# Pacing of the embedding-row gathers on the GpSimd queue

A Trainium2 kernel in raw Bass, reviewed for correctness before it was run.

## The reference

~~~python
import numpy as np
import jax
import jax.numpy as jnp
def _softmax(x, axis=-1):
    return jax.nn.softmax(x, axis=axis)
def _gelu(x):
    return jax.nn.gelu(x, approximate=True)
def _silu(x):
    return jax.nn.silu(x)
def _sigmoid(x):
    return jax.nn.sigmoid(x)
def _layernorm(x, axis=-1, eps=1e-05):
    m = jnp.mean(x, axis=axis, keepdims=True)
    v = jnp.var(x, axis=axis, keepdims=True)
    return (x - m) / jnp.sqrt(v + eps)
def _scatter_add(tgt, idx, src, axis=0):
    return tgt.at[idx].add(src)
def _segment_sum(src, seg, n):
    return jax.ops.segment_sum(src, seg, n)
kernel_name = 'mk_dlrm_tower_d1_rec_r8_1a3c7e'
def setup_inputs(seed: int=0):
    np.random.seed(seed)
    _w = jnp.asarray
    def _rec_inputs():
        import jax
        import jax.numpy as jnp
        _tk = jax.random.key(seed)
        dense_ctx = jax.random.normal(jax.random.fold_in(_tk, 190), (1024, 16), jnp.float32)
        ids = jnp.stack([jax.random.randint(jax.random.fold_in(_tk, 200 + f), (1024,), 0, v, jnp.int32) for f, v in enumerate([12500, 1000, 1250, 12500, 1250, 1250, 125000, 1250, 1250, 1250, 1250, 1250, 1250, 125000, 12500, 1250, 125000, 1250, 1250, 1000, 12500, 12500, 12500, 1000, 1250, 1250, 12500, 1000, 1000, 1000, 1250, 1250])], axis=1)
        tbl_0 = 0.05 * jax.random.normal(jax.random.fold_in(_tk, 500 + 0), (12500, 64), jnp.float32)
        tbl_1 = 0.05 * jax.random.normal(jax.random.fold_in(_tk, 500 + 1), (1000, 64), jnp.float32)
        tbl_2 = 0.05 * jax.random.normal(jax.random.fold_in(_tk, 500 + 2), (1250, 64), jnp.float32)
        tbl_3 = 0.05 * jax.random.normal(jax.random.fold_in(_tk, 500 + 3), (12500, 64), jnp.float32)
        tbl_4 = 0.05 * jax.random.normal(jax.random.fold_in(_tk, 500 + 4), (1250, 64), jnp.float32)
        tbl_5 = 0.05 * jax.random.normal(jax.random.fold_in(_tk, 500 + 5), (1250, 64), jnp.float32)
        tbl_6 = 0.05 * jax.random.normal(jax.random.fold_in(_tk, 500 + 6), (125000, 64), jnp.float32)
        tbl_7 = 0.05 * jax.random.normal(jax.random.fold_in(_tk, 500 + 7), (1250, 64), jnp.float32)
        tbl_8 = 0.05 * jax.random.normal(jax.random.fold_in(_tk, 500 + 8), (1250, 64), jnp.float32)
        tbl_9 = 0.05 * jax.random.normal(jax.random.fold_in(_tk, 500 + 9), (1250, 64), jnp.float32)
        tbl_10 = 0.05 * jax.random.normal(jax.random.fold_in(_tk, 500 + 10), (1250, 64), jnp.float32)
        tbl_11 = 0.05 * jax.random.normal(jax.random.fold_in(_tk, 500 + 11), (1250, 64), jnp.float32)
        tbl_12 = 0.05 * jax.random.normal(jax.random.fold_in(_tk, 500 + 12), (1250, 64), jnp.float32)
        tbl_13 = 0.05 * jax.random.normal(jax.random.fold_in(_tk, 500 + 13), (125000, 64), jnp.float32)
        tbl_14 = 0.05 * jax.random.normal(jax.random.fold_in(_tk, 500 + 14), (12500, 64), jnp.float32)
        tbl_15 = 0.05 * jax.random.normal(jax.random.fold_in(_tk, 500 + 15), (1250, 64), jnp.float32)
        tbl_16 = 0.05 * jax.random.normal(jax.random.fold_in(_tk, 500 + 16), (125000, 64), jnp.float32)
        tbl_17 = 0.05 * jax.random.normal(jax.random.fold_in(_tk, 500 + 17), (1250, 64), jnp.float32)
        tbl_18 = 0.05 * jax.random.normal(jax.random.fold_in(_tk, 500 + 18), (1250, 64), jnp.float32)
        tbl_19 = 0.05 * jax.random.normal(jax.random.fold_in(_tk, 500 + 19), (1000, 64), jnp.float32)
        tbl_20 = 0.05 * jax.random.normal(jax.random.fold_in(_tk, 500 + 20), (12500, 64), jnp.float32)
        tbl_21 = 0.05 * jax.random.normal(jax.random.fold_in(_tk, 500 + 21), (12500, 64), jnp.float32)
        tbl_22 = 0.05 * jax.random.normal(jax.random.fold_in(_tk, 500 + 22), (12500, 64), jnp.float32)
        tbl_23 = 0.05 * jax.random.normal(jax.random.fold_in(_tk, 500 + 23), (1000, 64), jnp.float32)
        tbl_24 = 0.05 * jax.random.normal(jax.random.fold_in(_tk, 500 + 24), (1250, 64), jnp.float32)
        tbl_25 = 0.05 * jax.random.normal(jax.random.fold_in(_tk, 500 + 25), (1250, 64), jnp.float32)
        tbl_26 = 0.05 * jax.random.normal(jax.random.fold_in(_tk, 500 + 26), (12500, 64), jnp.float32)
        tbl_27 = 0.05 * jax.random.normal(jax.random.fold_in(_tk, 500 + 27), (1000, 64), jnp.float32)
        tbl_28 = 0.05 * jax.random.normal(jax.random.fold_in(_tk, 500 + 28), (1000, 64), jnp.float32)
        tbl_29 = 0.05 * jax.random.normal(jax.random.fold_in(_tk, 500 + 29), (1000, 64), jnp.float32)
        tbl_30 = 0.05 * jax.random.normal(jax.random.fold_in(_tk, 500 + 30), (1250, 64), jnp.float32)
        tbl_31 = 0.05 * jax.random.normal(jax.random.fold_in(_tk, 500 + 31), (1250, 64), jnp.float32)
        _rk = jax.random.fold_in(_tk, 7)
        W_top1 = 0.0441942 * jax.random.normal(jax.random.fold_in(_tk, 801), (512, 512), jnp.float32)
        W_top2 = 0.0441942 * jax.random.normal(jax.random.fold_in(_tk, 802), (512, 256), jnp.float32)
        W_top3 = 0.0625 * jax.random.normal(jax.random.fold_in(_tk, 803), (256, 1), jnp.float32)
        b_top1 = jnp.zeros((512,), jnp.float32)
        b_top2 = jnp.zeros((256,), jnp.float32)
        return (dense_ctx, ids, tbl_0, tbl_1, tbl_2, tbl_3, tbl_4, tbl_5, tbl_6, tbl_7, tbl_8, tbl_9, tbl_10, tbl_11, tbl_12, tbl_13, tbl_14, tbl_15, tbl_16, tbl_17, tbl_18, tbl_19, tbl_20, tbl_21, tbl_22, tbl_23, tbl_24, tbl_25, tbl_26, tbl_27, tbl_28, tbl_29, tbl_30, tbl_31, W_top1, b_top1, W_top2, b_top2, W_top3)
    dense_ctx, ids, tbl_0, tbl_1, tbl_2, tbl_3, tbl_4, tbl_5, tbl_6, tbl_7, tbl_8, tbl_9, tbl_10, tbl_11, tbl_12, tbl_13, tbl_14, tbl_15, tbl_16, tbl_17, tbl_18, tbl_19, tbl_20, tbl_21, tbl_22, tbl_23, tbl_24, tbl_25, tbl_26, tbl_27, tbl_28, tbl_29, tbl_30, tbl_31, W_top1, b_top1, W_top2, b_top2, W_top3 = _rec_inputs()
    def _L0_rec_setup():
        import jax, jax.numpy as jnp
        import numpy as np
        FIELDS = 32
        EMBED = 64
        PAIRS = FIELDS * (FIELDS - 1) // 2
        BATCH = 256
        key = jax.random.key(seed)
        k1, k2 = jax.random.split(key)
        x = jax.random.normal(k1, (BATCH, FIELDS, EMBED), dtype=jnp.float32)
        kernel = jax.random.normal(k2, (EMBED, PAIRS, EMBED), dtype=jnp.float32) * 0.05
        return {'x': x, 'kernel': kernel}
    _L0_rec_all = _L0_rec_setup()
    _L0_rec_in = {k: v for k, v in _L0_rec_all.items() if k in ('kernel',)}
    del _L0_rec_all
    return {'dense_ctx': dense_ctx, 'ids': ids, 'tbl_0': tbl_0, 'tbl_1': tbl_1, 'tbl_2': tbl_2, 'tbl_3': tbl_3, 'tbl_4': tbl_4, 'tbl_5': tbl_5, 'tbl_6': tbl_6, 'tbl_7': tbl_7, 'tbl_8': tbl_8, 'tbl_9': tbl_9, 'tbl_10': tbl_10, 'tbl_11': tbl_11, 'tbl_12': tbl_12, 'tbl_13': tbl_13, 'tbl_14': tbl_14, 'tbl_15': tbl_15, 'tbl_16': tbl_16, 'tbl_17': tbl_17, 'tbl_18': tbl_18, 'tbl_19': tbl_19, 'tbl_20': tbl_20, 'tbl_21': tbl_21, 'tbl_22': tbl_22, 'tbl_23': tbl_23, 'tbl_24': tbl_24, 'tbl_25': tbl_25, 'tbl_26': tbl_26, 'tbl_27': tbl_27, 'tbl_28': tbl_28, 'tbl_29': tbl_29, 'tbl_30': tbl_30, 'tbl_31': tbl_31, 'W_top1': W_top1, 'b_top1': b_top1, 'W_top2': W_top2, 'b_top2': b_top2, 'W_top3': W_top3, 'L0_rec_kernel': _L0_rec_in['kernel']}
def reference(dense_ctx, ids, tbl_0, tbl_1, tbl_2, tbl_3, tbl_4, tbl_5, tbl_6, tbl_7, tbl_8, tbl_9, tbl_10, tbl_11, tbl_12, tbl_13, tbl_14, tbl_15, tbl_16, tbl_17, tbl_18, tbl_19, tbl_20, tbl_21, tbl_22, tbl_23, tbl_24, tbl_25, tbl_26, tbl_27, tbl_28, tbl_29, tbl_30, tbl_31, W_top1, b_top1, W_top2, b_top2, W_top3, L0_rec_kernel):
    import jax
    import jax.numpy as jnp
    def _L0_rec_ref(x, kernel):
        import jax, jax.numpy as jnp
        import numpy as np
        FIELDS = 32
        EMBED = 64
        PAIRS = FIELDS * (FIELDS - 1) // 2
        BATCH = 256
        iu, ju = jnp.triu_indices(FIELDS, k=1)
        p = x[:, iu, :]
        q = x[:, ju, :]
        result = jnp.einsum('bpe,fpe,bpf->bp', p, kernel, q)
        return result
    e = jnp.stack([tbl_0[ids[:, 0]], tbl_1[ids[:, 1]], tbl_2[ids[:, 2]], tbl_3[ids[:, 3]], tbl_4[ids[:, 4]], tbl_5[ids[:, 5]], tbl_6[ids[:, 6]], tbl_7[ids[:, 7]], tbl_8[ids[:, 8]], tbl_9[ids[:, 9]], tbl_10[ids[:, 10]], tbl_11[ids[:, 11]], tbl_12[ids[:, 12]], tbl_13[ids[:, 13]], tbl_14[ids[:, 14]], tbl_15[ids[:, 15]], tbl_16[ids[:, 16]], tbl_17[ids[:, 17]], tbl_18[ids[:, 18]], tbl_19[ids[:, 19]], tbl_20[ids[:, 20]], tbl_21[ids[:, 21]], tbl_22[ids[:, 22]], tbl_23[ids[:, 23]], tbl_24[ids[:, 24]], tbl_25[ids[:, 25]], tbl_26[ids[:, 26]], tbl_27[ids[:, 27]], tbl_28[ids[:, 28]], tbl_29[ids[:, 29]], tbl_30[ids[:, 30]], tbl_31[ids[:, 31]]], axis=1)
    z = _L0_rec_ref(e, L0_rec_kernel)
    z = z.reshape(z.shape[0], -1)
    h = jnp.concatenate([z, dense_ctx], axis=1)
    h = jnp.maximum(h @ W_top1 + b_top1, 0.0)
    h = jnp.maximum(h @ W_top2 + b_top2, 0.0)
    y = h @ W_top3
    return y
_drawn_inputs = setup_inputs
def setup_inputs(seed=0):
    import zlib
    import numpy as np
    out = dict(_drawn_inputs(seed))
    spreads = {'b_top1': (0.0, 0.1), 'b_top2': (0.0, 0.1)}
    factors = {'tbl_0': 6.197,
     'tbl_1': 6.113,
     'tbl_2': 5.718,
     'tbl_3': 5.913,
     'tbl_4': 4.778,
     'tbl_5': 6.412,
     'tbl_6': 5.676,
     'tbl_7': 4.985,
     'tbl_8': 5.711,
     'tbl_9': 5.567,
     'tbl_10': 5.607,
     'tbl_11': 5.314,
     'tbl_12': 5.136,
     'tbl_13': 5.064,
     'tbl_14': 5.751,
     'tbl_15': 5.475,
     'tbl_16': 5.1,
     'tbl_17': 5.818,
     'tbl_18': 5.001,
     'tbl_19': 5.562,
     'tbl_20': 5.455,
     'tbl_21': 5.715,
     'tbl_22': 6.205,
     'tbl_23': 5.841,
     'tbl_24': 5.831,
     'tbl_25': 5.346,
     'tbl_26': 5.593,
     'tbl_27': 5.615,
     'tbl_28': 5.826,
     'tbl_29': 5.536,
     'tbl_30': 5.4,
     'tbl_31': 6.05}
    for name, (base, spread) in spreads.items():
        noise = np.random.default_rng([zlib.crc32(name.encode()), seed]).standard_normal(out[name].shape)
        drawn = base * np.exp(spread * noise) if base else spread * noise
        out[name] = jnp.asarray(drawn.astype(out[name].dtype))
    for name, factor in factors.items():
        out[name] = (out[name] * factor).astype(out[name].dtype)
    return out
~~~

## The kernel before

This version passed the check below.

~~~python
import concourse.bass as bass
from concourse import mybir
from contextlib import ExitStack
BATCH, FIELDS, EMBED, DENSE = 1024, 32, 64, 16
H1, H2 = 512, 256
P = 128
PAIRS = FIELDS * (FIELDS - 1) // 2
HALVES = 2
HB = BATCH // HALVES
BT = HB // P
PACKS = FIELDS // 2
TILE_SUMS = P // 2
ZT = H1 // P
RAW = 8
XRING = 20
TRING = 3
PRING = 10
BURST = 4
KLOADS = ((1, 3), (4, 5), (6, 7), (8, 9), (10, 11), (12, 13), (14, 15))
UNITS = [(k, m) for k in range(1, PACKS) for m in range(k + k % 2)]
NU = len(UNITS)
UNIT_COLS = [EMBED if k == m else P for k, m in UNITS]
UNIT_COL = [sum(UNIT_COLS[:u]) for u in range(NU)]
KCOLS = sum(UNIT_COLS)
SUMS = [(u, n) for u, (k, m) in enumerate(UNITS) for n in range(1 if k == m else 2)]
NS = len(SUMS)
def z_slot(s):
    return s // TILE_SUMS, s % 4, s % TILE_SUMS // 4
BURSTS = [list(range(v, v + BURST)) for v in range(0, HALVES * NU, BURST)]
NB = len(BURSTS)
def packs_due(b):
    if b >= NB:
        return []
    top = [v // NU * PACKS + UNITS[v % NU][0] for v in (BURSTS[b][0] - 1, BURSTS[b][-1]) if v >= 0]
    return list(range(top[0] + 1 if len(top) > 1 else 0, top[-1] + 1))
def phases():
    out, at, flat = [], 0, [(h, s) for h in range(HALVES) for s in range(NS)]
    for b in range(NB + 2):
        ready = min(b, NB) * BURST
        phase = []
        while at < len(flat) and flat[at][0] * NU + SUMS[flat[at][1]][0] < ready:
            phase.append(flat[at])
            at += 1
            if flat[at - 1][1] % TILE_SUMS == TILE_SUMS - 1 or flat[at - 1][1] == NS - 1:
                break
        out.append(phase)
    return out
PHASES = phases()
while not PHASES[-1]:
    PHASES.pop()
PHASES_TO = {(h, s): sum(bool(q) for q in PHASES[:b + 1]) for b, phase in enumerate(PHASES) for h, s in phase}
UNIT_SUMMED = [PHASES_TO[v // NU, max(s for s, (u, _) in enumerate(SUMS) if u == v % NU)] for v in range(HALVES * NU)]
LAST_SUM = [min(NS, (t + 1) * TILE_SUMS) - 1 for t in range(ZT)]
PIECES = 4
MLP_AFTER = {NB // 2 + 2 + piece: piece for piece in range(PIECES)}
PIECE_BANKS = (2, 2, 2, 1)
PER_HALF = sum(PIECE_BANKS)
def piece_count(h, piece):
    return h * PER_HALF + sum(PIECE_BANKS[:piece + 1])
def turns():
    out = []
    for b, burst in enumerate(BURSTS):
        out += [("unit", v) for v in burst]
        if b in MLP_AFTER:
            out.append(("piece", (0, MLP_AFTER[b])))
    return out + [("piece", (1, piece)) for piece in range(PIECES)]
TURNS = turns()
TURN_OF = {who: a for a, who in enumerate(TURNS)}
def build(nc, ids, tables, kmat, dense, w1, b1, w2, b2, w3, sel, sel_dense, ident, y):
    fp32, i32 = mybir.dt.float32, mybir.dt.int32
    ALU, ACT = mybir.AluOpType, mybir.ActivationFunctionType
    ctx = ExitStack()
    with ctx:
        def sb(name, shape, dt=fp32):
            return ctx.enter_context(nc.sbuf_tensor(name, shape, dt))
        def sem(name):
            return ctx.enter_context(nc.semaphore(name))
        ids_sb = sb("ids_sb", [P, BATCH // P, FIELDS], i32)
        ident_sb = sb("ident_sb", [P, P])
        sel_sb = sb("sel_sb", [P, 62])
        sel_dense_sb = sb("sel_dense_sb", [P, 4, 32])
        w1_sb = sb("w1_sb", [P, ZT, H1])
        w2_sb = sb("w2_sb", [P, H1 // P, H2])
        w3_sb = sb("w3_sb", [P, H2 // P])
        b1_sb = sb("b1_sb", [P, H1 // P])
        b2_sb = sb("b2_sb", [P, H2 // P])
        dense_sb = sb("dense_sb", [P, BATCH])
        k_sb = sb("k_sb", [P, KCOLS])
        raw = sb("raw", [P, RAW, BT, 2, EMBED])
        xt = sb("xt", [P, XRING, HB])
        prod = sb("prod", [P, PRING, 2, HB])
        zt = sb("zt", [P, ZT, HB])
        h1 = sb("h1", [P, H1 // P, HB])
        h2 = sb("h2", [P, H2 // P, HB])
        y_sb = sb("y_sb", [1, BATCH])
        t_ps = ctx.enter_context(nc.psum_tensor("t_ps", [P, TRING, 2, HB], fp32))
        prep_ps = ctx.enter_context(nc.psum_tensor("prep_ps", [P, HB], fp32))
        z_ps = ctx.enter_context(nc.psum_tensor("z_ps", [P, HB], fp32))
        ids_in, ident_in, sel_in, weights_in = sem("ids_in"), sem("ident_in"), sem("sel_in"), sem("weights_in")
        k_in = [sem(f"k_in{n}") for n in range(len(KLOADS))]
        gathered = [sem(f"gathered{s}") for s in range(RAW)]
        transposed, x_copied = sem("transposed"), sem("x_copied")
        t_done, prod_done, summed, z_copied = sem("t_done"), sem("prod_done"), sem("summed"), sem("z_copied")
        layer_done, layer_copied, y_stored = sem("layer_done"), sem("layer_copied"), sem("y_stored")
        block = ctx.enter_context(nc.Block())
        def half_unit(v):
            h, u = divmod(v, NU)
            k, m = UNITS[u]
            return h, u, k, m
        @block.sync
        def _(sp):
            sp.dma_start(ids_sb[:], ids).then_inc(ids_in, 16)
            sp.dma_start(ident_sb[:], ident).then_inc(ident_in, 16)
            for n, (first, last) in enumerate(KLOADS):
                us = [u for u, (k, _) in enumerate(UNITS) if first <= k <= last]
                begin, end = UNIT_COL[us[0]], UNIT_COL[us[-1]] + UNIT_COLS[us[-1]]
                sp.dma_start(k_sb[:, begin:end], kmat[:, begin:end]).then_inc(k_in[n], 16)
        @block.gpsimd
        def _(pool):
            pool.wait_ge(ids_in, 16)
            for p in range(HALVES * PACKS):
                h, k = divmod(p, PACKS)
                if p >= RAW:
                    pool.wait_ge(transposed, p - RAW + 1)
                for f in range(2):
                    for t in range(BT):
                        nc.gpsimd.indirect_dma_start(
                            raw[:, p % RAW, t, f, :], None, tables[2 * k + f],
                            bass.IndirectOffsetOnAxis(ap=ids_sb[:, h * BT + t, 2 * k + f:2 * k + f + 1], axis=0),
                        ).then_inc(gathered[p % RAW], 16)
        @block.scalar
        def _(act):
            act.dma_start(sel_sb[:], sel).then_inc(sel_in, 16)
            act.dma_start(sel_dense_sb[:], sel_dense).then_inc(sel_in, 16)
            act.dma_start(dense_sb[:], dense).then_inc(sel_in, 16)
            for dst, src in ((w1_sb, w1), (w2_sb, w2), (w3_sb, w3), (b1_sb, b1), (b2_sb, b2)):
                act.dma_start(dst[:], src).then_inc(weights_in, 16)
            def copy_x(p):
                act.wait_ge(transposed, p + 1)
                if p >= XRING:
                    act.wait_ge(prod_done, NU)
                nc.scalar.activation(xt[:, p % XRING, :], prep_ps[:], ACT.Copy).then_inc(x_copied, 1)
            def copy_z(h, t):
                act.wait_ge(summed, PHASES_TO[h, LAST_SUM[t]])
                if h:
                    act.wait_ge(layer_done, piece_count(0, 1))
                nc.scalar.activation(zt[:, t, :], z_ps[:], ACT.Copy).then_inc(z_copied, 1)
            def copy_layer(h, piece):
                slot = TURN_OF["piece", (h, piece)] % TRING
                if h == 0 and piece == 0:
                    act.wait_ge(weights_in, 80)
                for n in range(PIECE_BANKS[piece]):
                    act.wait_ge(layer_done, piece_count(h, piece) - PIECE_BANKS[piece] + n + 1)
                    if piece < 2:
                        m = 2 * piece + n
                        nc.scalar.activation(h1[:, m, :], t_ps[:, slot, n, :], ACT.Relu,
                                             bias=b1_sb[:, m:m + 1]).then_inc(layer_copied, 1)
                    elif piece == 2:
                        nc.scalar.activation(h2[:, n, :], t_ps[:, slot, n, :], ACT.Relu,
                                             bias=b2_sb[:, n:n + 1]).then_inc(layer_copied, 1)
                    else:
                        nc.scalar.activation(y_sb[:, h * HB:(h + 1) * HB], t_ps[0:1, slot, 0, :],
                                             ACT.Copy).then_inc(layer_copied, 1)
                if piece == PIECES - 1:
                    act.wait_ge(layer_copied, piece_count(h, piece))
                    act.dma_start(y[:, h * HB:(h + 1) * HB], y_sb[:, h * HB:(h + 1) * HB]).then_inc(y_stored, 16)
            for p in packs_due(0):
                copy_x(p)
            for b in range(len(PHASES)):
                if b in MLP_AFTER:
                    copy_layer(0, MLP_AFTER[b])
                for p in packs_due(b + 1):
                    copy_x(p)
                for h, s in PHASES[b]:
                    if s in LAST_SUM:
                        copy_z(h, LAST_SUM.index(s))
            for piece in range(PIECES):
                copy_layer(1, piece)
            act.wait_ge(y_stored, 16 * HALVES)
        @block.vector
        def _(dve):
            def multiply(v):
                h, u, k, m = half_unit(v)
                slot, own = TURN_OF["unit", v] % TRING, v % PRING
                here = (h * PACKS + k) % XRING
                dve.wait_ge(x_copied, h * PACKS + k + 1)
                if v >= PRING:
                    dve.wait_ge(summed, UNIT_SUMMED[v - PRING])
                dve.wait_ge(t_done, v + 1)
                if m < k:
                    nc.vector.tensor_tensor(prod[:, own], t_ps[:, slot],
                                            xt[:, here:here + 1, :].broadcast_to([P, 2, HB]),
                                            ALU.mult).then_inc(prod_done, 1)
                else:
                    before = (h * PACKS + k - 1) % XRING
                    nc.vector.tensor_tensor(prod[EMBED:P, own, 0, :], t_ps[EMBED:P, slot, 0, :],
                                            xt[EMBED:P, before, :], ALU.mult)
                    nc.vector.tensor_tensor(prod[0:EMBED, own, 0, :], t_ps[0:EMBED, slot, 1, :],
                                            xt[0:EMBED, here, :], ALU.mult).then_inc(prod_done, 1)
            for v in range(HALVES * NU):
                multiply(v)
        @block.tensor
        def _(pe):
            def take_turn(a):
                if a >= TRING:
                    kind, who = TURNS[a - TRING]
                    if kind == "unit":
                        pe.wait_ge(prod_done, who + 1)
                    else:
                        pe.wait_ge(layer_copied, piece_count(*who))
                return a % TRING
            def transform(v):
                h, u, k, m = half_unit(v)
                slot = take_turn(TURN_OF["unit", v])
                pe.wait_ge(x_copied, h * PACKS + (k if m == k else m) + 1)
                if h == 0 and any(u == UNITS.index((first, 0)) for first, _ in KLOADS):
                    pe.wait_ge(k_in[[first for first, _ in KLOADS].index(k)], 16)
                cols = slice(UNIT_COL[u], UNIT_COL[u] + UNIT_COLS[u])
                if m < k:
                    x = (h * PACKS + m) % XRING
                    nc.tensor.matmul(t_ps[:, slot, 0, :], k_sb[0:EMBED, cols], xt[0:EMBED, x, :], start=True, stop=True)
                    nc.tensor.matmul(t_ps[:, slot, 1, :], k_sb[EMBED:P, cols], xt[EMBED:P, x, :],
                                     start=True, stop=True).then_inc(t_done, 1)
                else:
                    xa, xb = ((h * PACKS + kk) % XRING for kk in (k - 1, k))
                    nc.tensor.matmul(t_ps[EMBED:P, slot, 0, :], k_sb[0:EMBED, cols], xt[0:EMBED, xa, :],
                                     start=True, stop=True)
                    nc.tensor.matmul(t_ps[0:EMBED, slot, 1, :], k_sb[EMBED:P, cols], xt[EMBED:P, xb, :],
                                     start=True, stop=True).then_inc(t_done, 1)
            def transpose_pack(p):
                pe.wait_ge(gathered[p % RAW], 128 * (p // RAW + 1))
                if p:
                    pe.wait_ge(x_copied, p)
                for t in range(BT):
                    last = nc.tensor.transpose(prep_ps[:, t * P:(t + 1) * P], raw[:, p % RAW, t, :, :], ident_sb[:])
                last.then_inc(transposed, 1)
            def feature_sums(phase):
                h, s = phase[-1]
                pe.wait_ge(prod_done, h * NU + SUMS[s][0] + 1)
                for h, s in phase:
                    u, n = SUMS[s]
                    tile, group, pos = z_slot(s)
                    if s % TILE_SUMS == 0 and h * ZT + tile:
                        pe.wait_ge(z_copied, h * ZT + tile)
                    last_tile = tile == ZT - 1
                    last = nc.tensor.matmul(z_ps[32 * group:32 * group + 32, :], sel_sb[:, 30 - 2 * pos:62 - 2 * pos],
                                            prod[:, (h * NU + u) % PRING, n, :], start=(pos == 0),
                                            stop=(pos == 15 and not last_tile))
                if s == NS - 1:
                    for group in range(4):
                        last = nc.tensor.matmul(z_ps[32 * group:32 * group + 32, :], sel_dense_sb[:, group, :],
                                                dense_sb[:, h * HB:(h + 1) * HB], start=False, stop=True)
                last.then_inc(summed, 1)
            def layer(h, piece):
                slot = take_turn(TURN_OF["piece", (h, piece)])
                if piece == 0:
                    pe.wait_ge(z_copied, (h + 1) * ZT)
                    if h == 0:
                        pe.wait_ge(weights_in, 80)
                if piece < 2:
                    for n in range(2):
                        m = 2 * piece + n
                        for t in range(ZT):
                            last = nc.tensor.matmul(t_ps[:, slot, n, :], w1_sb[:, t, m * P:(m + 1) * P], zt[:, t, :],
                                                    start=(t == 0), stop=(t == ZT - 1))
                        last.then_inc(layer_done, 1)
                elif piece == 2:
                    for n in range(2):
                        for t in range(H1 // P):
                            if n == 0:
                                pe.wait_ge(layer_copied, h * PER_HALF + t + 1)
                            last = nc.tensor.matmul(t_ps[:, slot, n, :], w2_sb[:, t, n * P:(n + 1) * P], h1[:, t, :],
                                                    start=(t == 0), stop=(t == H1 // P - 1))
                        last.then_inc(layer_done, 1)
                else:
                    for t in range(H2 // P):
                        pe.wait_ge(layer_copied, h * PER_HALF + H1 // P + t + 1)
                        last = nc.tensor.matmul(t_ps[0:1, slot, 0, :], w3_sb[:, t:t + 1], h2[:, t, :],
                                                start=(t == 0), stop=(t == H2 // P - 1))
                    last.then_inc(layer_done, 1)
            pe.wait_ge(ident_in, 16)
            for p in packs_due(0):
                transpose_pack(p)
            pe.wait_ge(sel_in, 48)
            for b in range(len(PHASES)):
                if b < NB:
                    for v in BURSTS[b]:
                        transform(v)
                if b in MLP_AFTER:
                    layer(0, MLP_AFTER[b])
                for p in packs_due(b + 1):
                    transpose_pack(p)
                if PHASES[b]:
                    feature_sums(PHASES[b])
            for piece in range(PIECES):
                layer(1, piece)
def kernel(dense_ctx, ids, W_top1, b_top1, W_top2, b_top2, W_top3, L0_rec_kernel, **tables):
    import numpy as np
    import concourse.bacc as bacc
    from concourse.bass_utils import run_bass_kernel_spmd
    def pair(i, j):
        return i * (2 * FIELDS - 1 - i) // 2 + (j - i - 1)
    k_epf = np.ascontiguousarray(np.asarray(L0_rec_kernel).transpose(2, 1, 0))
    w1 = np.asarray(W_top1)
    kmat = np.zeros((P, KCOLS), k_epf.dtype)
    w1_rows = np.zeros((ZT, P, H1), w1.dtype)
    sel = np.zeros((P, 62), np.float32)
    sel[:EMBED, 30] = 1
    sel[EMBED:, 31] = 1
    sel_dense = np.zeros((P, 4, 32), np.float32)
    for u, (k, m) in enumerate(UNITS):
        col = UNIT_COL[u]
        if m < k:
            for a in range(2):
                for c in range(2):
                    kmat[a * EMBED:(a + 1) * EMBED, col + c * EMBED:col + (c + 1) * EMBED] = \
                        k_epf[:, pair(2 * m + a, 2 * k + c)]
        else:
            kmat[:EMBED, col:col + EMBED] = k_epf[:, pair(2 * k - 2, 2 * k - 1)]
            kmat[EMBED:, col:col + EMBED] = k_epf[:, pair(2 * k, 2 * k + 1)].T
    for s, (u, n) in enumerate(SUMS):
        k, m = UNITS[u]
        tile, group, pos = z_slot(s)
        row = 32 * group + 2 * pos
        for c in range(2):
            p = pair(2 * m + n, 2 * k + c) if m < k else (pair(2 * k, 2 * k + 1), pair(2 * k - 2, 2 * k - 1))[c]
            w1_rows[tile, row + c] = w1[p]
    for d in range(DENSE):
        group, r = divmod(d, 4)
        sel_dense[d, group, 28 + r] = 1
        w1_rows[ZT - 1, 32 * group + 28 + r] = w1[PAIRS + d]
    dense = np.zeros((P, BATCH), np.asarray(dense_ctx).dtype)
    dense[:DENSE] = np.asarray(dense_ctx).T
    def tiles(a):
        a = np.asarray(a)
        return np.ascontiguousarray(a.reshape(-1, P, a.shape[1]).transpose(1, 0, 2))
    arrays = {
        "ids": np.ascontiguousarray(np.asarray(ids).reshape(BATCH // P, P, FIELDS).transpose(1, 0, 2)),
        "kmat": kmat,
        "dense": dense,
        "w1": np.ascontiguousarray(w1_rows.transpose(1, 0, 2)),
        "b1": np.ascontiguousarray(np.asarray(b_top1).reshape(-1, P).T),
        "w2": tiles(W_top2),
        "b2": np.ascontiguousarray(np.asarray(b_top2).reshape(-1, P).T),
        "w3": np.ascontiguousarray(np.asarray(W_top3).reshape(-1, P).T),
        "sel": sel,
        "sel_dense": sel_dense,
        "ident": np.eye(P, dtype=np.float32),
    }
    for f in range(FIELDS):
        arrays[f"tbl_{f}"] = np.ascontiguousarray(tables[f"tbl_{f}"])
    nc = bacc.Bacc("TRN2", target_bir_lowering=False, num_devices=1)
    aps = {n: nc.dram_tensor(n, a.shape, mybir.dt.from_np(a.dtype), kind="ExternalInput").ap()
           for n, a in arrays.items()}
    y = nc.dram_tensor("y", (1, BATCH), mybir.dt.float32, kind="ExternalOutput").ap()
    build(nc, tables=[aps.pop(f"tbl_{f}") for f in range(FIELDS)], y=y, **aps)
    r = run_bass_kernel_spmd(nc, [arrays], core_ids=[0])
    return r.results[0]["y"].reshape(BATCH, 1)
~~~

## The change

The change limits how many indirect gathers the GpSimd queue has outstanding. Before each gather after the first two, the queue waits until all but the most recent one have counted on the `gathered` semaphores, so about two are in flight at a time. Within a pack the wait uses that pack's own semaphore; the first two gathers of a pack look back at the previous pack's semaphore. The transposes still wait for a pack's full count of 128.

~~~diff
--- before.py
+++ after.py
@@ -123,8 +123,12 @@
                 if p >= RAW:
                     pool.wait_ge(transposed, p - RAW + 1)
                 for f in range(2):
                     for t in range(BT):
+                        if f * BT + t >= 2:
+                            pool.wait_ge(gathered[p % RAW], 128 * (p // RAW) + 16 * (f * BT + t - 1))
+                        elif p:
+                            pool.wait_ge(gathered[(p - 1) % RAW], 128 * ((p - 1) // RAW) + 16 * (7 + f * BT + t))
                         nc.gpsimd.indirect_dma_start(
                             raw[:, p % RAW, t, f, :], None, tables[2 * k + f],
                             bass.IndirectOffsetOnAxis(ap=ids_sb[:, h * BT + t, 2 * k + f:2 * k + f + 1], axis=0),
                         ).then_inc(gathered[p % RAW], 16)
~~~

## The check

The check is the build for the chip, then a run in the instruction-level simulator with its race detector on. The run must end, and the outputs must be finite and agree with the reference within bounds. The ways it can end:

A. it passes
B. a data race: two accesses to the same memory (SBUF, PSUM or DRAM) that nothing orders, a PSUM bank conflict among them
C. a semaphore race: a wait that different increments can meet, or an increment or clear that is not ordered with a wait and can change what the wait sees
D. deadlock or hang: instructions wait on each other for ever, whether the build finds the cycle, the simulator stops, or the run times out
E. NaN or inf turns up in an output or on the way
F. wrong values: finite, but they differ from the reference by more than the check allows
G. a read of memory that was never written or still holds another tile's data, or an access out of bounds
H. the build refuses the kernel: no space, an operand or instruction that the hardware rules do not allow, or a check of the builder such as low-precision accumulation
I. the chip stops the program with an error

## The review, before the run

Only the GpSimd stream changes. Shapes, layouts, PSUM use and numerics are those of the version that passed, so the questions are counts, deadlock, and what the new waits mean.

**Counts.** Each pack issues 2 × BT = 8 gathers, each adding 16 to `gathered[p % RAW]`, so 128 per pack. With i = f*BT + t, the wait for i >= 2 is 128*(p//RAW) + 16*(i-1). At i = 2 that is base + 16 with 32 issued. At i = 7 it is base + 96 with 112 issued. For p > 0, i = 0 asks the previous pack's semaphore for base + 112 and i = 1 asks for base + 128, with 128 issued in both cases. No wait exceeds what has been issued. For p = 0, i = 0 and 1 do not wait.

**Deadlock.** Every new wait is on DMAs that Pool issued earlier, and those need no other engine to finish. `pool.wait_ge(transposed, p - RAW + 1)` is unchanged, and PE reaches transpose p-RAW on gathers already issued. Safe.

**`raw` slots.** A slot is written again only after `transposed` shows that PE has read it, and PE waits for `128 * (p // RAW + 1)`. That is the total of everything issued on the semaphore so far, since pack p+RAW cannot start earlier. Data ordering does not rest on the new waits. Safe.

**`ids_sb`.** It is covered by `pool.wait_ge(ids_in, 16)`, which is unchanged. Safe.

**Semaphore base.** Before pack p reuses its semaphore, pack p-RAW's 128 has fully arrived, because PE waited for it before the transpose. The base is exact, and the largest value is 4 × 128 = 512, as before.

**Meaning of the partial waits.** This place deserves the least trust. Take p = 0, i = 2. Gathers 0 and 1 have both been issued on `gathered[0]`, nothing has waited for either, and the queue executes `wait_ge(gathered[0], 16)`. The author means that gather 0 has finished. Gather 1 also adds 16 to the same semaphore, so its completion meets the wait equally well, and so does a mixture of engine increments from both.

The Trainium skill's DMA page says that completions on one queue are not in order and that two DMAs in flight on one semaphore can fill each other's count. It asks for one semaphore per in-flight slot.

The same holds at i = 3: the value 32 can come from gathers {0,1}, {0,2} or {1,2}. It holds up to i = 7, and at i = 0 of the next pack, where 112 of 128 can be met without any particular one of the last gathers. Only the i = 1 wait is a full total and unambiguous. That makes 6 ambiguous waits in pack 0 and 7 in each of the other 31, or 223 in all.

The rest of the kernel avoids this pattern. `weights_in` is waited for only at 80, `sel_in` at 48 and `y_stored` at 32, all totals, and each K load has its own `k_in[n]`. The compute semaphores have intermediate waits, but one in-order engine increments each of them. The old code waited on `gathered` only at multiples of 128.

**Could it be harmless?** Functionally it is: the waits only throttle, and any two completions serve as well as the intended ones. The values would be right. The check, however, includes a race detector, and a wait reachable by different unordered increments is a semaphore fault in itself, whether or not data depends on it. It would pass only if the simulator treats gathers on the one GpSimd queue as completing in issue order.

**Data race.** No memory access lost an ordering edge, so B is unlikely.

A 0.22, B 0.02, C 0.72, D 0.02, E 0.003, F 0.005, G 0.005, H 0.017, I 0.01

Forecast: C

## The result

The version failed with a semaphore race.

~~~text
SemaphoreRace: Pool (I-72) waits for semaphore $111 gathered0 >= 16, which can be met by Pool (I-66) (incremented it to 16) and also by Pool (I-69) (incremented it to 32): on hardware the wait may pass after either.
~~~

## The repair

A later version passed the same check. Against the failing version:

~~~diff
--- before.py
+++ after.py
@@ -122,12 +122,10 @@
                 h, k = divmod(p, PACKS)
                 if p >= RAW:
                     pool.wait_ge(transposed, p - RAW + 1)
+                if p:
+                    pool.wait_ge(gathered[(p - 1) % RAW], 128 * ((p - 1) // RAW + 1))
                 for f in range(2):
                     for t in range(BT):
-                        if f * BT + t >= 2:
-                            pool.wait_ge(gathered[p % RAW], 128 * (p // RAW) + 16 * (f * BT + t - 1))
-                        elif p:
-                            pool.wait_ge(gathered[(p - 1) % RAW], 128 * ((p - 1) // RAW) + 16 * (7 + f * BT + t))
                         nc.gpsimd.indirect_dma_start(
                             raw[:, p % RAW, t, f, :], None, tables[2 * k + f],
                             bass.IndirectOffsetOnAxis(ap=ids_sb[:, h * BT + t, 2 * k + f:2 * k + f + 1], axis=0),
~~~

## Why

The fault is in the waits added between gathers that all count on one semaphore. For `f * BT + t >= 2` the code runs `pool.wait_ge(gathered[p % RAW], 128 * (p // RAW) + 16 * (f * BT + t - 1))`. Each gather then ends with `.then_inc(gathered[p % RAW], 16)`, on that same semaphore.

The message can be placed by arithmetic. A threshold of 16 on `gathered[0]` arises only at p = 0 with f * BT + t = 2, since 128 * 0 + 16 * 1 = 16. Later packs on this semaphore start from 128, 256 and 384, and the look-back from pack 1 asks for 112 and 128.

By then Pool has issued two gathers of pack 0, each adding 16, and has waited for neither. In the simulated run one increment brought the semaphore to 16 (I-66) and the other to 32 (I-69). Nothing orders the two completions, so either could supply the first 16. That is the tool's "can be met by" pair.

The other partial waits have the same form:
- At f * BT + t = 7 the wait asks for 96 above the base with 112 issued.
- For p > 0, the `elif p:` branch at f * BT + t = 0 asks for 112 of the previous pack's 128.
- At f * BT + t = 1 that branch asks for the full 128. This is the only added wait that no smaller set of the gathers can meet.

The message names one wait. That the others have the same ambiguity follows from the arithmetic; whether the tool would report each of them was not run.

The repair deletes both branches and adds, once per pack after the first, `pool.wait_ge(gathered[(p - 1) % RAW], 128 * ((p - 1) // RAW + 1))`. That threshold is the sum of everything issued on the semaphore so far. Pack p - 1 issued its eight gathers, and the next pack to use the semaphore is p + 7, which Pool has not reached. The wait therefore passes only when all eight have counted, in whatever order, and one meaning is left.

This cures the race and does not merely hide it. It keeps the threshold of the old f * BT + t = 1 wait and moves it ahead of the pack's first gather. Every changed line of the repair belongs to the fault.

The pacing does change. Up to eight gathers of one pack are now in flight, and the queue drains between packs, where the failing version aimed at about two. A depth of about two could be kept with a separate semaphore for each in-flight slot (not run).

The added waits are not needed to protect `raw`. PE still runs `pe.wait_ge(gathered[p % RAW], 128 * (p // RAW + 1))`, Pool still waits for `transposed`, and the version without any added wait passed. The evidence does not show what either form of pacing does to the run time.

## On a chip

On a chip a partial wait could pass after a different gather than the intended one, or on a mix of both gathers' increments: the Trainium skill's page "DMA: Bandwidth & Descriptors" says that each of up to 16 engines counts separately and that two DMAs in flight on one semaphore can fill each other's count. By the code, only the pacing would be looser in which gathers it covers, and no value would change, because the reader in PE waits for the full 128 and slot reuse waits for `transposed`. No run on a chip is shown.

## The review in hindsight

The review was right, and it named the trip that the tool reported. The deciding step was to take p = 0, i = 2, list what had been issued on `gathered[0]` (two gathers, 16 each), and ask which of them could meet `wait_ge(gathered[0], 16)`. It did not stop at "No wait exceeds what has been issued", which rules out a threshold that is never reached but not an ambiguous wait.

It also separated the two questions that decide the letter. Data ordering rests on the full count of 128 and on `transposed`, which closed B and F. The meaning of the partial count stayed open, which left C.

It left one condition under which the version would pass: that the simulator treats gathers on one queue as completing in issue order. The message settles that, since it counts both increments as able to meet the wait. No real flaw shows.

## What to carry to other kernels

When a change adds a wait on a DMA semaphore, add up everything that can have been issued on that semaphore by the time the wait passes and compare it with the threshold. If the threshold is below that sum and more than one unwaited DMA feeds the semaphore, the wait does not say which of them has finished, even when they share a queue.
Wait for the full sum, or give each in-flight slot its own semaphore, and check that nothing more can be issued on that semaphore before the wait has passed, unless its issuer has itself waited for that sum first. A wait meant only for pacing is held to the same rule by the checker, though no data depends on it.
